# A change to a kernel

A Trainium2 kernel in raw Bass. Each change is traced through the code before it is run; then its result is given, and at the end why.

## The inputs

From the reference program:

~~~python
kernel_name = 'mk_hybrid_d2_jaxref_r8_e9b8e3'
~~~

The reference program's inputs, by name, type and shape:

~~~text
L0_attn_a_x: float32 [4, 1024, 128]
L0_attn_a_ln_gamma: float32 [128]
L0_attn_a_ln_beta: float32 [128]
L0_attn_a_W_up: float32 [128, 128]
L0_attn_a_b_up: float32 [128]
L0_attn_a_conv_w: float32 [64, 1, 3]
L0_attn_a_conv_b: float32 [64]
L0_attn_a_W_delta: float32 [64, 64]
L0_attn_a_b_delta: float32 [64]
L0_attn_a_W_B: float32 [64, 32]
L0_attn_a_W_C: float32 [64, 32]
L0_attn_a_A_log: float32 [64, 32]
L0_attn_a_D: float32 [64]
L0_attn_a_W_down: float32 [64, 128]
L0_attn_a_b_down: float32 [128]
L0_attn_b_W: float32 [128, 128]
L0_ffn_w_router: float32 [128]
L0_ffn_W_qkv: float32 [384, 128]
L0_ffn_W_out: float32 [128, 128]
L0_ffn_g1: float32 [128]
L0_ffn_g2: float32 [128]
L0_ffn_W1: float32 [341, 128]
L0_ffn_W2: float32 [341, 128]
L0_ffn_W3: float32 [128, 341]
L1_attn_a_WQ: float32 [128, 128]
L1_attn_a_WK: float32 [128, 128]
L1_attn_a_WV: float32 [128, 128]
L1_attn_a_WO: float32 [128, 128]
L1_attn_b_ln_g: float32 [128]
L1_attn_b_ln_b: float32 [128]
L1_attn_b_W_in: float32 [512, 128]
L1_attn_b_W_x: float32 [96, 256]
L1_attn_b_W_dt: float32 [256, 64]
L1_attn_b_b_dt: float32 [256]
L1_attn_b_W_out: float32 [128, 256]
L1_attn_b_conv_w: float32 [256, 1, 4]
L1_attn_b_conv_b: float32 [256]
L1_attn_b_A_log: float32 [256, 16]
L1_attn_b_D_param: float32 [256]
L1_attn_b_alpha: float32 [1]
L1_ffn_wqkv: float32 [2, 128, 1536]
L1_ffn_q_scale: float32 [2, 64]
L1_ffn_k_scale: float32 [2, 64]
L1_ffn_wo: float32 [2, 512, 128]
L1_ffn_ln_g: float32 [2, 128]
L1_ffn_ln_b: float32 [2, 128]
L1_ffn_w1: float32 [2, 128, 682]
L1_ffn_b1: float32 [2, 682]
L1_ffn_w2: float32 [2, 341, 128]
L1_ffn_b2: float32 [2, 128]
~~~

## The kernel

This version passes the check below. Parts that the changes do not touch are left out, as marked.

~~~python
from contextlib import ExitStack
import numpy as np
import concourse.bass as bass
from concourse import mybir
F32 = mybir.dt.float32
BF16 = mybir.dt.bfloat16
U32 = mybir.dt.uint32
ALU = mybir.AluOpType
ACT = mybir.ActivationFunctionType
AX_X = mybir.AxisListType.X
P = 128
D = 128
BATCH, SEQ = 4, 1024
TOK = BATCH * SEQ
TILES = TOK // P
TPB = SEQ // P
# ... lines 17 to 21 left out
        self.sem, self.base = sem, 0
    def at(self, n):
        return self.base + n
# ... lines 25 to 33 left out
def layernorm(k, second_eps=None, sp_first=None, turn=None):
# ... lines 35 to 38 left out
    stats, moments, added, rstd, shift, by_dve, by_act, taken = [k.count("ln_" + n) for n in names]
    turned = [k.count(f"ln_turned{u}") for u in range(2 * BATCH)] if turn else []
# ... lines 41 to 46 left out
    with ExitStack() as mem:
# ... lines 48 to 56 left out
        def place(u):
            return turn[0][:, (u // 2) * turn[1] + turn[2] + (u % 2) * BANK:][:, 0:BANK]
        block = mem.enter_context(nc.Block())
        @block.vector
        def _(dve):
# ... lines 62 to 88 left out
            if turn:
                for u in (4, 5):
                    dve.wait_ge(turned[u].sem, turned[u].at(1))
# ... lines 92 to 97 left out
        def _(act):
            def normal(u):
                q = u // 2
                act.wait_ge(shift.sem, shift.at(q + 1))
                for t in range(HALF * u, HALF * (u + 1)):
                    if second_eps is not None:
                        z = act.activation(k.ZZ[:, t, :], X[:, t, :], ACT.Identity, scale=RSTD2[:, t:t + 1], bias=SHIFT[:, t:t + 1])
                    else:
                        z = act.activation(Z[:, k.zindex(t), :], X[:, t, :], ACT.Identity, scale=RSTD[:, t:t + 1], bias=SHIFT[:, t:t + 1])
                z.then_inc(by_act.sem, 1)
            def take(u):
                act.wait_ge(turned[u].sem, turned[u].at(1))
# ... lines 110 to 113 left out
            elif turn:
# ... lines 115 to 124 left out
        if turn:
            @block.tensor
            def _(pe):
                for u in (0, 1, 2, 4, 5, 3, 6, 7):
# ... lines 129 to 134 left out
                    mm.then_inc(turned[u].sem, 1)
# ... lines 136 to 154 left out
    if turn:
        for t in turned:
            t.passed(1)
        taken.passed(2 * BATCH)
def scan(k, batches, halves_n, delta, du, parts, rows, stored, sel, a_col, fold, diag, u, out, gate, spare):
    nc = k.nc
    J, U = 16, 4
# ... lines 162 to 164 left out
    lane_in = [k.count(f"scan_lane_in{s}") for s in range(U)]
# ... lines 166 to 168 left out
    for s in credited:
        s.passed(U)
    runs = [(b, hf) for b in range(batches) for hf in range(halves_n)]
    with ExitStack() as mem:
# ... lines 173 to 188 left out
        def steps(eng, body, begin=None):
            for o in range(len(runs)):
                if begin:
                    begin(o)
                with eng.Fori(0, J // U - 2) as jj:
                    for s in range(U):
                        body(o, jj * U + s, s)
                for j in range(J - 2 * U, J):
                    body(o, j, j % U)
        @block.sync
        def _(sp):
            for s in credited:
                sp.sem_inc(s.sem, U)
            sp.wait_ge(*stored)
            def body(o, j, s):
                sp.wait_ge(input_up.sem, input_up.at(o * J + j - U + 1))
                for place, source in rows(runs[o][0], j):
                    sp.dma_start(b_lane[place, s % U, :], source).then_inc(lane_in[s % U].sem, 16)
# ... lines 207 to 248 left out
        def _(pool):
            def weigh_rest(o, j, s):
# ... lines 251 to 254 left out
                pool.tensor_tensor(weight[:, s % 2, MAIN:SEQ], state[s % U][:, MAIN:SEQ], c_rest[:, s % 2], ALU.mult).then_inc(
                    weighted_rest.sem, 1)
            def product(o, j, s):
                i = o * J + j
                pool.wait_ge(lane_in[s % U].sem, lane_in[s % U].at((i - s % U + U) * (16 * pieces // U)))
                pool.wait_ge(scanned.sem, scanned.at(i - 1))
                pool.tensor_tensor(inputs[:, s % 2], b_lane[:, s % U], du(*runs[o]), ALU.mult).then_inc(input_up.sem, 1)
# ... lines 262 to 269 left out
        def _(dve):
            def scan_step(o, j, s):
# ... lines 272 to 274 left out
                dve.tensor_tensor_scan(state[s % U], decay(s), inputs[:, s % 2], 0.0, ALU.mult, ALU.add).then_inc(
# ... lines 276 to 280 left out
            def body(o, j, s):
# ... lines 282 to 287 left out
                dve.tensor_tensor(weight[:, s % 2, 0:MAIN], state[s % U][:, 0:MAIN], two(2)[:, 0:MAIN], ALU.mult).then_inc(
# ... lines 289 to 296 left out
    for s in lane_in:
        s.passed(n * J // U * 16 * pieces)
def mamba_small(k):
    nc, w = k.nc, k.w
    DI, NS, KC = 64, 32, 3
    layernorm(k, second_eps=1e-5, sp_first=k.load_first)
    first_weights(k)
    A = k.arena
    FT = A[1]
    LEFT = k.arena_wide[:, 0:BATCH * (SEQ + KC - 1)].rearrange("p (b t) -> p b t", b=BATCH)
    R = A[3][0:DI].rearrange("p (b t) -> p b t", b=BATCH)
    DELTA = A[1].rearrange("p (b t) -> p b t", b=BATCH)
    U = A[0].rearrange("p (b t) -> p b t", b=BATCH)
    DU = A[2].rearrange("p (b t) -> p b t", b=BATCH)
    TMP = A[4].rearrange("p (s t) -> p s t", t=SEQ)
    PARTS = A[5].bitcast(BF16)[:, 0:BATCH * SEQ].rearrange("p (b t) -> p b t", b=BATCH)
    REST = A[5][:, 2 * SEQ:4 * SEQ].rearrange("p (s t) -> p s t", t=SEQ)
# ... lines 314 to 330 stand in the diff
    with nc.Block() as block:
        @block.sync
        def _(sp):
            sp.dma_start(selt[:, :], k.dram["c_sel1"]).then_inc(loaded.sem, 16)
            k.load_later(sp, later)
            sp.wait_ge(loaded.sem, loaded.at(16))
            for b in range(BATCH):
                sp.wait_ge(x_in.sem, x_in.at(b + 1))
                sp.dma_start(kept[b], XT[b][NPART:P, :]).then_inc(stored.sem, 16)
            sp.wait_ge(later.sem, later.at(k.later_loads))
        @block.tensor
        def _(pe):
            def free(item):
                kind, b = item
                if kind == "turn":
                    pe.wait_ge(normed.sem, normed.at(b + 1))
                elif kind == "left":
                    pe.wait_ge(left.sem, left.at(b + 2))
                elif kind == "right":
                    pe.wait_ge(right.sem, right.at(b + 1))
                elif kind == "x":
                    pe.wait_ge(x_in.sem, x_in.at(b + 1))
# ... lines 353 to 359 left out
            for n, item in enumerate(order):
                if n >= 4:
                    free(order[n - 4])
                kind, b = item
                place, normal = two(item), FT[:, b * SEQ:(b + 1) * SEQ]
                if kind == "turn":
                    for j in range(TPB):
                        mm = pe.transpose(place[:, P * j:P * (j + 1)], k.ZZ[:, b * TPB + j, :], k.ident)
                    mm.then_inc(turned.sem, 1)
                elif kind == "left":
                    pe.wait_ge(normed.sem, normed.at(b + 1))
                    product(place, w["up_left2"], normal).then_inc(left_up.sem, 1)
                elif kind == "right":
                    pe.wait_ge(normed.sem, normed.at(b + 1))
                    product(place[0:DI], w["W_up"][:, DI:2 * DI], normal).then_inc(right_up.sem, 1)
                elif kind == "x":
                    pe.wait_ge(u_up.sem, u_up.at(b + 1))
                    product(place, w["cb4"], U[0:DI, b, :]).then_inc(x_up.sem, 1)
                else:
                    pe.wait_ge(u_up.sem, u_up.at(b + 1))
                    product(place, w["delta2"], U[0:DI, b, :]).then_inc(d_up.sem, 1)
        @block.scalar
        def _(act):
            def norm(b):
                act.wait_ge(turned.sem, turned.at(b + 1))
                act.activation(FT[:, b * SEQ:(b + 1) * SEQ], two(("turn", b)), ACT.Identity, scale=w["ln_gamma"],
                               bias=w["ln_beta"]).then_inc(normed.sem, 1)
            def take_left(b):
                act.wait_ge(left_up.sem, left_up.at(b + 1))
                act.activation(LEFT[:, b, KC - 1:], two(("left", b)), ACT.Identity, bias=w["b_left2"]).then_inc(left.sem, 1)
            def gate(b):
                act.wait_ge(right_up.sem, right_up.at(b + 1))
                act.activation(R[:, b, :], two(("right", b))[0:DI], ACT.Silu, bias=w["b_right"]).then_inc(right.sem, 1)
            def channels(b):
                act.wait_ge(conv.sem, conv.at(KC * (b + 1)))
                act.activation(U[:, b, :], TMP[:, b], ACT.Silu, bias=w["conv_b2"]).then_inc(u_up.sem, 1)
            def take_x(b):
                act.wait_ge(x_up.sem, x_up.at(b + 1))
                act.wait_ge(added.sem, added.at(b + 1))
                act.activation(XT[b], two(("x", b)), ACT.Copy).then_inc(x_in.sem, 1)
            def sizes(b):
                act.wait_ge(d_up.sem, d_up.at(b + 1))
                act.activation(TMP[:, b], two(("d", b)), ACT.Abs, bias=w["b_delta2"]).then_inc(size.sem, 1)
            def decays(b):
                act.wait_ge(size.sem, size.at(b + 1))
                act.activation(TMP[:, b], TMP[:, b], ACT.Exp, scale=-1.0).then_inc(decay.sem, 1)
            act.wait_ge(left.sem, left.at(1))
            norm(0)
            norm(1)
# ... lines 409 to 436 stand in the diff
        @block.vector
        def _(dve):
            def convolve(b):
                acc = TMP[:, b]
                dve.wait_ge(left.sem, left.at(b + 2))
                dve.tensor_scalar(acc, LEFT[:, b, 0:SEQ], w["conv_w2"][:, 0:1], None, ALU.mult).then_inc(conv.sem, 1)
                for tap in range(1, KC):
                    dve.wait_ge(conv.sem, conv.at(KC * b + tap))
                    dve.scalar_tensor_tensor(out=acc, in0=LEFT[:, b, tap:tap + SEQ], scalar=w["conv_w2"][:, tap:tap + 1],
                                             in1=acc, op0=ALU.mult, op1=ALU.add).then_inc(conv.sem, 1)
            def positive(b):
                dve.wait_ge(size.sem, size.at(b + 1))
                dve.tensor_scalar(DELTA[:, b, :], two(("d", b)), w["b_delta2"], 0.0, ALU.add, ALU.max).then_inc(d_taken.sem, 1)
            def two_parts(b):
                s = b % 2
                dve.wait_ge(first.sem, first.at(b + 1))
                if b >= 2:
                    dve.wait_ge(done.sem, done.at(b - 1))
                dve.tensor_tensor(REST[0:NPART, s, :], XT[b][0:NPART], PARTS[0:NPART, b, :], ALU.subtract).then_inc(rest.sem, 1)
                dve.wait_ge(rest.sem, rest.at(b + 1))
                dve.tensor_copy(PARTS[NS:2 * NS, b, :], REST[NS:2 * NS, s, :])
                dve.tensor_copy(PARTS[2 * NS:NPART, b, :], REST[2 * NS:NPART, s, :]).then_inc(mid.sem, 1)
            def third_part(b):
                dve.wait_ge(mid.sem, mid.at(b + 1))
# ... lines 461 to 474 stand in the diff
            two_parts(2)
            positive(3)
            third_part(2)
            two_parts(3)
            third_part(3)
            for b in range(BATCH):
# ... lines 481 to 509 stand in the diff
         lambda b, j: [(slice(DI * n, DI * (n + 1)),
                        kept[b][bass.ds(j + 16 * n, 1)].rearrange("a t -> (a t)").partition_broadcast(DI)) for n in range(2)],
         (stored.sem, stored.at(16 * BATCH)),
         lambda j: selt[:, bass.ds(j * P, P)], lambda hf, j: w["A1"][:, bass.ds(j, 1)], w["fold"], lambda hf: w["D1"],
# ... lines 514 to 520 stand in the diff
    with nc.Block() as block:
        @block.tensor
        def _(pe):
            for b in range(len(batches)):
                if b >= 2:
                    pe.wait_ge(added.sem, added.at(b - 1))
                for j in range(TPB):
                    o = k.bank[2 * (b % 2) + j // 4][:, P * (j % 4):P * (j % 4 + 1)]
                    t = (b * TPB + j) * P
                    for n, (src, wt) in enumerate(zip(sources, weights)):
                        mm = pe.matmul(o, src[:, t:t + P], wt, start=n == 0, stop=n == len(sources) - 1)
                mm.then_inc(up.sem, 1)
        @block.vector
        def _(dve):
            for b, seq in enumerate(batches):
                x = k.X[:, seq * TPB:(seq + 1) * TPB, :]
                y = k.psum[:, 2 * (b % 2) * BANK:(2 * (b % 2) + 2) * BANK].rearrange("p (j d) -> p j d", d=D)
                dve.wait_ge(up.sem, up.at(b + 1))
                if scale is None:
                    dve.tensor_tensor(x, x, y, ALU.add).then_inc(added.sem, 1)
                else:
                    dve.scalar_tensor_tensor(out=x, in0=y, scalar=scale, in1=x, op0=ALU.mult,
                                             op1=ALU.add).then_inc(added.sem, 1)
    for s in (up, added):
        s.passed(len(batches))
def mamba_large(k):
    nc, w = k.nc, k.w
    HV, KC, NS = 2, 4, 16
# ... lines 549 to 551 left out
    PAIR = 2
# ... lines 553 to 560 left out
    def quad(a):
        return a.rearrange("p (h b t) -> p h b t", h=HV, b=PAIR)
    U, DELTA, DU, R = (quad(k.arena[n]) for n in (0, 1, 2, 3))
    LEFT = k.arena_wide[:, 0:HV * PAIR * (SEQ + KC - 1)].rearrange("p (h b t) -> p h b t", h=HV, b=PAIR)
    TMP = quad(k.arena[4])
    REST = k.arena6.rearrange("p (s t) -> p s t", t=SEQ)
    PARTS = k.arena[5].bitcast(BF16)[:, 0:PAIR * SEQ].rearrange("p (b t) -> p b t", b=PAIR)
    kept = nc.dram_tensor("scan_rows_large", (BATCH, NS, SEQ), F32).ap()
    stored = k.count("m7_stored")
    for pair in range(BATCH // PAIR):
        prepare(k, pair, FT, LEFT, XW, SW, U, R, DELTA, DU, TMP, REST, PARTS, HV, PAIR, GAP, NPART, NS,
                kept[pair * PAIR:(pair + 1) * PAIR], stored, loaded)
        scan(k, PAIR, HV, lambda b, hf: DELTA[:, hf, b, :], lambda b, hf: DU[:, hf, b, :],
             lambda b, c: PARTS[0:NPART, b, c * BANK:(c + 1) * BANK],
             lambda b, j: [(slice(0, P), kept[pair * PAIR + b][bass.ds(j, 1)].rearrange("a t -> (a t)").partition_broadcast(P))],
             (stored.sem, stored.at(16 * PAIR * (pair + 1))),
             lambda j: selt[:, bass.ds(j * P, P)], lambda hf, j: w["A7"][:, hf, bass.ds(j, 1)], k.ident,
             lambda hf: w["D7"][:, hf, :], lambda b, hf, c: U[:, hf, b, c * BANK:(c + 1) * BANK],
             lambda b, hf: R[:, hf, b, :], lambda b, hf: R[:, hf, b, :],
             [k.arena[5][:, n * SEQ:(n + 1) * SEQ] for n in (2, 3)])
        project_back(k, [R[:, hf].rearrange("p b t -> p (b t)") for hf in range(HV)],
                     [w["w7_outT"][:, hf, :] for hf in range(HV)], range(pair * PAIR, (pair + 1) * PAIR), w["alpha"])
    mem.close()
def prepare(k, pair, FT, LEFT, XW, SW, U, R, DELTA, DU, TMP, REST, PARTS, HV, PAIR, GAP, NPART, NS, kept, stored, loaded):
    nc, w, bank, psum = k.nc, k.w, k.bank, k.psum
    KC = 4
    names = ("resid", "turned", "normed", "weights", "cleared", "spread", "left_up", "left", "conv", "u", "right_up", "right",
             "x_up", "x_in", "d_up", "size", "decay", "log", "d_taken", "delta", "first", "rest", "mid", "parts")
    (resid, turned, normed, weights, cleared, spread, left_up, left, conv, u_up, right_up, right,
     x_up, x_in, d_up, size, decay, log, d_taken, delta_up, first, rest, mid, done) = [k.count("m7_" + n) for n in names]
    XT = REST[:, 2:2 + PAIR, :]
    order = [("turn", b) for b in range(BATCH)] if pair == 0 else []
    for b in range(PAIR):
        order += [(kind, HV * b + hf) for kind in ("left", "right") for hf in range(HV)]
    order += [("x", 0), ("d", 0), ("d", 1), ("x", 1), ("d", 2), ("d", 3)]
    def two(item):
        s = order.index(item) % 4
        return psum[:, 2 * s * BANK:(2 * s + 2) * BANK]
    with nc.Block() as block:
        @block.sync
        def _(sp):
# ... lines 602 to 606 left out
            for b in range(PAIR):
                sp.wait_ge(x_in.sem, x_in.at(b + 1))
                sp.dma_start(kept[b], XT[NPART:NPART + NS, b, :]).then_inc(stored.sem, 16)
        @block.tensor
        def _(pe):
            def free(item):
                kind, i = item
                if kind == "turn":
                    pe.wait_ge(normed.sem, normed.at(i + 1))
                elif kind == "left":
                    pe.wait_ge(left.sem, left.at(i + 2))
                elif kind == "right":
                    pe.wait_ge(right.sem, right.at(i + 1))
                elif kind == "x":
                    pe.wait_ge(x_in.sem, x_in.at(i + 1))
# ... lines 622 to 624 left out
            def turn(b, place):
                for j in range(TPB):
                    mm = pe.transpose(place[:, P * j:P * (j + 1)], k.ZZ[:, b * TPB + j, :], k.ident)
                mm.then_inc(turned.sem, 1)
            def project(b, q, place):
                if pair == 0:
                    pe.wait_ge(normed.sem, normed.at(b + 1))
                for c in range(2):
                    at = (pair * PAIR + b) * SEQ + c * BANK
                    mm = pe.matmul(place[:, c * BANK:(c + 1) * BANK], w["w7_inT"][:, q * P:(q + 1) * P], FT[:, at:at + BANK], start=True, stop=True)
                return mm
            def of_channels(b, place):
                pe.wait_ge(u_up.sem, u_up.at(HV * (b + 1)))
                if pair == 0:
                    pe.wait_ge(weights.sem, weights.at(3))
                for c in range(2):
                    for hf in range(HV):
                        mm = pe.matmul(place[:, c * BANK:(c + 1) * BANK], XW[:, hf, :], U[:, hf, b, c * BANK:(c + 1) * BANK],
                                       start=hf == 0, stop=hf == HV - 1)
                mm.then_inc(x_up.sem, 1)
            def steps(n, place):
                b, hf = n // HV, n % HV
                pe.wait_ge(x_in.sem, x_in.at(b + 1))
# ... lines 648 to 652 left out
                mm.then_inc(d_up.sem, 1)
            for n, item in enumerate(order):
                if n >= 4:
                    free(order[n - 4])
                kind, i = item
                if kind == "turn":
                    turn(i, two(item))
                elif kind == "left":
                    project(i // HV, i % HV, two(item)).then_inc(left_up.sem, 1)
                elif kind == "right":
                    project(i // HV, HV + i % HV, two(item)).then_inc(right_up.sem, 1)
# ... lines 664 to 668 left out
        def _(act):
            def sizes(b):
                for hf in range(HV):
                    n = HV * b + hf
                    act.wait_ge(d_up.sem, d_up.at(n + 1))
                    act.activation(TMP[:, hf, b, :], two(("d", n)), ACT.Abs, bias=w["b7_dt"][:, hf:hf + 1]).then_inc(size.sem, 1)
# ... lines 675 to 679 left out
            for b in range(PAIR):
                for hf in range(HV):
                    n = HV * b + hf
                    act.wait_ge(right_up.sem, right_up.at(n + 1))
                    act.activation(R[:, hf, b, :], two(("right", n)), ACT.Silu).then_inc(right.sem, 1)
                for hf in range(HV):
                    if b == PAIR - 1 and hf == HV - 1:
                        sizes(0)
                    n = HV * b + hf
                    act.wait_ge(conv.sem, conv.at(KC * (n + 1)))
                    act.activation(U[:, hf, b, :], TMP[:, hf, b, :], ACT.Silu, bias=w["conv7_b"][:, hf:hf + 1]).then_inc(u_up.sem, 1)
            for b in range(PAIR):
                if b:
                    sizes(b)
# ... lines 694 to 697 left out
                for hf in range(HV):
                    n = HV * b + hf
                    act.wait_ge(decay.sem, decay.at(n + 1))
                    act.activation(TMP[:, hf, b, :], TMP[:, hf, b, :], ACT.Ln, bias=1.0).then_inc(log.sem, 1)
        @block.vector
        def _(dve):
            dve.memset(LEFT[:, :, :, 0:KC - 1], 0.0).then_inc(left.sem, 1)
            if pair == 0:
                for b in range(BATCH):
                    dve.wait_ge(turned.sem, turned.at(b + 1))
                    dve.wait_ge(resid.sem, resid.at(b + 1))
                    dve.tensor_scalar(FT[:, b * SEQ:(b + 1) * SEQ], two(("turn", b)), w["ln7_g"], w["ln7_b"], ALU.mult, ALU.add).then_inc(normed.sem, 1)
            def take_x(b):
                dve.wait_ge(x_up.sem, x_up.at(b + 1))
                dve.tensor_copy(XT[:, b, :], two(("x", b))).then_inc(x_in.sem, 1)
            def convolve(n):
                b, hf = n // HV, n % HV
                dve.wait_ge(left_up.sem, left_up.at(n + 1))
                dve.tensor_copy(LEFT[:, hf, b, KC - 1:], two(("left", n))).then_inc(left.sem, 1)
                dve.wait_ge(left.sem, left.at(n + 2))
                acc, taps = TMP[:, hf, b, :], w["conv7_w"][:, hf, :]
                dve.tensor_scalar(acc, LEFT[:, hf, b, 0:SEQ], taps[:, 0:1], None, ALU.mult).then_inc(conv.sem, 1)
                for tap in range(1, KC):
                    dve.wait_ge(conv.sem, conv.at(KC * n + tap))
                    dve.scalar_tensor_tensor(out=acc, in0=LEFT[:, hf, b, tap:tap + SEQ], scalar=taps[:, tap:tap + 1],
                                             in1=acc, op0=ALU.mult, op1=ALU.add).then_inc(conv.sem, 1)
            for n in range(HV * PAIR - 1):
                convolve(n)
            take_x(0)
            convolve(HV * PAIR - 1)
            def positive(b):
                for hf in range(HV):
                    n = HV * b + hf
                    dve.wait_ge(size.sem, size.at(n + 1))
                    dve.tensor_scalar(DELTA[:, hf, b, :], two(("d", n)), w["b7_dt"][:, hf:hf + 1], 0.0, ALU.add, ALU.max).then_inc(d_taken.sem, 1)
            def two_parts(b):
                dve.wait_ge(first.sem, first.at(b + 1))
                dve.tensor_tensor(REST[0:NPART, b, :], XT[0:NPART, b, :], PARTS[0:NPART, b, :], ALU.subtract).then_inc(rest.sem, 1)
                dve.wait_ge(rest.sem, rest.at(b + 1))
                dve.tensor_copy(PARTS[GAP:2 * GAP, b, :], REST[GAP:2 * GAP, b, :])
                dve.tensor_copy(PARTS[2 * GAP:NPART, b, :], REST[2 * GAP:NPART, b, :]).then_inc(mid.sem, 1)
            def third_part(b):
                dve.wait_ge(mid.sem, mid.at(b + 1))
                dve.tensor_tensor(PARTS[2 * GAP:NPART, b, :], REST[2 * GAP:NPART, b, :], PARTS[2 * GAP:NPART, b, :], ALU.subtract).then_inc(done.sem, 1)
            def sum_up(b):
                for hf in range(HV):
                    n = HV * b + hf
# ... lines 745 to 752 stand in the diff
            third_part(0)
            sum_up(0)
            positive(1)
            two_parts(1)
            third_part(1)
            sum_up(1)
        @block.gpsimd
        def _(pool):
            if pair == 0:
                for b in range(BATCH):
                    pool.tensor_tensor(k.xpart(b), k.xpart(b), k.zpart(b), ALU.add).then_inc(resid.sem, 1)
                pool.memset(SW, 0.0).then_inc(cleared.sem, 1)
# ... lines 765 to 774 stand in the diff
        weights.passed(3)
        cleared.passed(1)
        spread.passed(64)
    for s in (x_up, x_in, first, rest, mid, done):
        s.passed(PAIR)
    for s in (left_up, u_up, right_up, right, d_up, size, decay, log, d_taken, delta_up):
        s.passed(HV * PAIR)
    left.passed(HV * PAIR + 1)
    conv.passed(KC * HV * PAIR)
def in_pairs(eng, n, step, reach=2):
# ... lines 785 to 790 left out
def band_attention(k):
# ... lines 792 to 795 left out
    layernorm(k, turn=(ZT, stride, WIN))
    names = ("qw", "q", "scores", "peak", "probs", "pt", "pts", "o", "inverse", "relu", "added", "cleared", "resid")
    qw, q_up, scores, peak, probs, pt, pts, o_up, inverse, relu, added, cleared, resid = [k.count("band_" + n) for n in names]
    credited = (q_up, pts, relu, added, pt, o_up, inverse)
    with ExitStack() as mem:
# ... lines 801 to 830 left out
        with nc.Block() as block:
# ... lines 832 to 871 left out
            def _(act):
# ... lines 873 to 882 left out
                def step(i, s, ahead, before):
# ... lines 884 to 886 left out
                    act.activation(PR[:, s, WIN:WIN + KEYS], bank[2 + s][:, 0:KEYS], ACT.Exp, bias=low[:, s:s + 1],
# ... lines 888 to 919 left out
            def _(pool):
                for b in range(BATCH):
                    add = pool.tensor_tensor(k.xpart(b), k.xpart(b), k.zpart(b), ALU.add)
                add.then_inc(resid.sem, 1)
def causal_attention(k):
# ... lines 925 to 948 left out
    layernorm(k, turn=(FT, SEQ, 0), sp_first=clear_first)
    inverses = nc.dram_tensor("causal_inverses", (IN, SEQ), F32).ap()
    kept = nc.dram_tensor("causal_parts", (2, BATCH, P, PARTS, SEQ), BF16).ap()
    names = ("qk_up", "first", "second", "left", "third", "v_up", "v_in", "fed", "s1_up", "s1_free", "s2_up", "probs",
             "pv", "vs_in", "o_in", "sums_out", "inverse", "sums_in", "capped", "peak", "split", "zeroed", "inv_kept", "divided", "ready", "packed")
    (qk_up, first, second, left, third, v_up, v_in, fed, s1_up, s1_free, s2_up, probs, pv, vs_in, o_in, sums_out,
# ... lines 955 to 958 left out
    with ExitStack() as mem:
# ... lines 960 to 971 left out
        def load_round(sp, r, s):
            for m in range(2):
# ... lines 974 to 976 left out
                for a in range(PARTS):
                    for c in range(PARTS):
                        rows = slice((a * PARTS + c) * HD, (a * PARTS + c + 1) * HD)
# ... lines 980 to 990 left out
        second_units, after = [], {}
# ... lines 992 to 1005 left out
        def ring_steps(out, more):
            steps = []
            if more:
                ahead = soon if more > 1 else []
                steps = scoring[LEAD:] + ahead[0:2] + [("turn", 0)] + ahead[2:]
# ... lines 1011 to 1031 left out
        with nc.Block() as block:
            @block.sync
            def _(sp):
# ... lines 1035 to 1061 left out
                def invert(r):
                    sp.wait_ge(o_in.sem, o_in.at(r + 1))
                    for hh in range(IN):
                        strip = slice(STRIP * hh, STRIP * (hh + 1))
# ... lines 1066 to 1070 left out
                    for hh in range(IN):
                        sp.dma_start(INV[STRIP * hh:STRIP * hh + HD, :], inverses[hh].partition_broadcast(HD)).then_inc(sums_in.sem, 16)
# ... lines 1073 to 1097 left out
            def _(pool):
# ... lines 1099 to 1124 left out
                def values(r):
# ... lines 1126 to 1128 left out
                    rr = slice(r, r + 1) if isinstance(r, int) else bass.ds(r, 1)
# ... lines 1130 to 1138 left out
                def body(r, s, before, more, b, g):
# ... lines 1140 to 1153 left out
                    if more:
                        turn = b + 1 + (1 if s == 0 and before else 0)
                        split_maxima(r + 1, start + steps.index(("turn", 0)), s, (peaks_in[s].sem, peaks_in[s].at(turn * 16 * PARTS)))
# ... lines 1157 to 1165 left out
            def _(pe):
                pe.wait_ge(ready.sem, ready.at(1))
                for i, (c, m) in enumerate(CH):
                    if i >= 4:
                        pe.wait_ge(left.sem, left.at(i - 3))
# ... lines 1171 to 1184 left out
                def ring_step(step, n, r, s, g):
# ... lines 1186 to 1199 left out
                    elif kind == "turn":
# ... lines 1201 to 1234 left out
                pe.wait_ge(left.sem, left.at(len(CH)))
# ... lines 1236 to 1239 left out
                for n, step in enumerate(scoring + [("turn", 0)]):
# ... lines 1241 to 1270 left out
            def _(act):
                def part_two(i):
                    c, m = CH[i]
                    act.wait_ge(left.sem, left.at(i + 1))
# ... lines 1275 to 1304 left out
            def _(dve):
                for i, (c, m) in enumerate(CH):
# ... lines 1307 to 1309 left out
                    dve.tensor_tensor(REST[:, i % 2, :], bank[i % 4], parts[c // 2 % SPACES][:, m, 0, (c % 2) * BANK:][:, 0:BANK],
                                      ALU.subtract).then_inc(left.sem, 1)
# ... lines 1312 to 1316 left out
                def ring_step(step, n, r, b, g):
# ... lines 1318 to 1330 left out
                    elif kind == "turn":
# ... lines 1332 to 1344 left out
                for n, step in enumerate(scoring + [("turn", 0)] + soon):
# ... lines 1346 to 1433 left out
def local_tables(k, sp):
# ... lines 1435 to 1440 left out
    for depth in range(2):
        for m, name in enumerate(("q_scale", "k_scale")):
            row = d["L1_ffn_" + name][depth]
            sp.dma_start(scales[depth][:, 0, m, :], row.partition_broadcast(P)).then_inc(loaded.sem, 16)
            sp.dma_start(scales[depth][:, 1, m, 0:half], row[half:HD].partition_broadcast(P)).then_inc(loaded.sem, 16)
            sp.dma_start(scales[depth][:, 1, m, half:HD], row[0:half].partition_broadcast(P)).then_inc(loaded.sem, 16)
# ... lines 1447 to 1452 left out
def local_attention(k, depth, units):
# ... lines 1454 to 1458 left out
    A = k.arena
# ... lines 1460 to 1463 left out
     probs, pt_up, pt_in, o_up, inv_in, o_in, ot_up, ot_in, y_up, added, ready2, held, tq_up) = counts = [k.count("local_" + n) for n in names]
# ... lines 1465 to 1469 left out
     probs, pt_up, pt_in, o_up, inv_in, o_in, ot_up, ot_in, y_up, added, ready2, held, tq_up) = counts = [
# ... lines 1471 to 1474 left out
    def cut(i, first, shape):
        n = int(np.prod(shape))
        flat = A[i][:, first:first + n]
# ... lines 1478 to 1504 left out
    def in_steps(eng, step, after={}):
# ... lines 1506 to 1549 left out
    def tensor(pe):
# ... lines 1551 to 1577 left out
        def masks(i, j):
            pe.wait_ge(pt_in.sem, pt_in.at(i))
            pe.sem_inc(held.sem, 1)
            for n in range(2):
                for r in range(2):
                    part = slice(64 * r, 64 * r + 64)
                    o = bank[3 + r][64 * n:64 * n + 64, :].rearrange("p (c t) -> p c t", c=PAIRS)
                    rows = MASK[part, min(j, 1), n, :].unsqueeze(1).broadcast_to([64, PAIRS, P])
                    pe.matmul(o, k.identb[part, part], rows, start=True, stop=False, skip_group_check=True)
        def scores(i, s):
# ... lines 1588 to 1590 left out
            for c in range(PAIRS):
                for n in range(2):
                    for r in range(2):
                        rows = slice(64 * r, 64 * r + 64)
# ... lines 1595 to 1623 left out
        def output(i, turned):
            pe.wait_ge(ot_in.sem, ot_in.at(i + 1))
            pe.wait_ge(added.sem, added.at(i))
            pe.wait_ge(h_in.sem, h_in.at(turned))
# ... lines 1628 to 1671 left out
    def scalar(act):
# ... lines 1673 to 1698 left out
        def exponential(i, s):
            act.wait_ge(peak.sem, peak.at(i + 1))
            act.wait_ge(pt_up.sem, pt_up.at(i - 1))
            for h in range(HEADS):
                e = act.activation(PR[:, s, h, :], two(3)[:, h * P:(h + 1) * P], ACT.Exp, bias=LOW[:, s, h:h + 1])
# ... lines 1704 to 1736 left out
    def vector(dve):
        def rotate(i, s4, part):
# ... lines 1739 to 1742 left out
            def table(a, lo, hi):
                t = TABLE[:, bass.ds(j, 1), a, :, lo:hi].rearrange("p a m d -> p (a m) d")
                return t.unsqueeze(2).broadcast_to([P, 2, HEADS, hi - lo])
# ... lines 1746 to 1766 left out
        def normal(i, s):
# ... lines 1768 to 1772 left out
            dve.tensor_tensor(OS.rearrange("p (b h) d -> p b h d", b=2), o[:, :, :, 0:HD],
                              inv.unsqueeze(3).broadcast_to([P, 2, PAIRS, HD]), ALU.mult).then_inc(o_in.sem, 1)
# ... lines 1775 to 1825 left out
    def gpsimd(pool):
        def combine(i, s4):
# ... lines 1828 to 1832 left out
            pool.tensor_tensor(heads, heads, RN[:, s4, :].unsqueeze(2).broadcast_to([P, 2 * HEADS, HD]), ALU.mult).then_inc(
# ... lines 1834 to 1840 left out
        def norm(i, s4):
            pool.wait_ge(cs_in.sem, cs_in.at(i + 1))
            pool.tensor_tensor(COS[s4], COS[s4], SIN[s4], ALU.add).then_inc(ready2.sem, 1)
            power(i, s4)
            pool.wait_ge(ready2.sem, ready2.at(i + 1))
            pool.wait_ge(rn_in.sem, rn_in.at(2 * i + 2))
            heads = COS[s4].rearrange("p (h d) -> p h d", d=HD)
            pool.tensor_tensor(heads, heads, RN[:, s4, :].unsqueeze(2).broadcast_to([P, 2 * HEADS, HD]), ALU.mult).then_inc(
                rot.sem, 1)
        def clear():
            pool.memset(A[5][:, 0:2080], 1.0).then_inc(ones_in.sem, 1)
        def start():
            power(0, 0)
            combine(0, 0)
            norm(1, 1)
        def step(i, s4, ahead, before):
            if ahead > 1:
                norm(i + 2, (s4 + 2) % RING)
# ... lines 1859 to 1863 left out
    stage.added, stage.v_in = added, v_in
# ... lines 1865 to 1886 left out
def gated_units(k, depth, attention):
# ... lines 1888 to 1894 left out
    A = k.arena
# ... lines 1896 to 1898 left out
    GL = A[3][:, 2048:3072].rearrange("p (s t) -> p s t", s=2)
    PROD = A[4][:, 0:2 * NC * BANK].rearrange("p (s c t) -> p s c t", s=2, c=NC)
# ... lines 1901 to 1907 left out
    stats, moments, rstd, hn, t_up, hnt, ag_up, gelu, prod, y_up, added, held = counts = [k.count("units_" + n) for n in names]
# ... lines 1909 to 1914 left out
    stats, moments, rstd, hn, t_up, hnt, ag_up, gelu, prod, y_up, added, held = counts = [c.part(n) for c, n in zip(counts, lengths)]
# ... lines 1916 to 1940 left out
    def tensor(pe):
        def turn(u, s):
# ... lines 1943 to 1967 left out
        def steps(after):
            for u in range(UNITS):
# ... lines 1970 to 1976 left out
                if ahead:
                    turn(u + 1, 1 - s)
# ... lines 1979 to 1988 left out
        part.turn_first, part.product_first, part.steps = lambda: turn(0, 0), lambda: product(0, 0, 0), steps
        return part
    def scalar(act):
        def affine(u, s):
            act.wait_ge(t_up.sem, t_up.at(u + 1))
            act.wait_ge(ag_up.sem, ag_up.at(NC * (u - 1)))
            act.activation(HNT[:, s, :], bank[2], ACT.Identity, scale=w["ln"][:, 0:1], bias=w["ln"][:, 1:2]).then_inc(hnt.sem, 1)
        def gate(u, s, c):
# ... lines 1997 to 2000 left out
            act.activation(GL[0:r, (s + c) % 2, :], bank[sums(s + c) + 1][0:r, :], ACT.Gelu,
                           bias=w["b1"][0:r, 1, c:c + 1]).then_inc(gelu.sem, 1)
# ... lines 2003 to 2101 left out
    stage.added = added
    return stage
def routed_ffn(k):
# ... lines 2105 to 2114 left out
    A = k.arena
    FT = A[0]
    layernorm(k, turn=(FT, SEQ, 0))
    HOTR = A[1][:, 0:T * SEQ].rearrange("p (t s) -> p t s", t=T)
    HOTT = A[1][:, T * SEQ:2 * T * SEQ].rearrange("p (t j r) -> p t j r", t=T, j=TPB)
    IOTA = A[2][:, 0:SEQ]
    SCORE = A[2][0:BATCH, SEQ:3 * SEQ].rearrange("p (s t) -> p s t", s=2)
    MASK = A[2][:, 3 * SEQ:3 * SEQ + BANK // 2].bitcast(BF16)
    QB = A[3].rearrange("p (b h q) -> p b h q", b=BATCH, h=HEADS)
    E = A[4][:, 0:BATCH * BANK].rearrange("p (b c t) -> p b c t", b=BATCH, c=TOP)
    PT = A[5][0:CAP, :].rearrange("p (b c r) -> p b c r", b=BATCH, c=HEADS // 2)
    at = [0]
# ... lines 2127 to 2151 left out
    with nc.Block() as block:
        @block.sync
        def _(sp):
            d = k.dram
            sp.dma_start(IOTA, d["c_iota"].partition_broadcast(P)).then_inc(c["loaded"].sem, 16)
# ... lines 2157 to 2160 left out
        def _(pool):
            for b in range(BATCH):
                inc(pool.tensor_tensor(k.xpart(b), k.xpart(b), k.zpart(b), ALU.add), "resid")
# ... lines 2164 to 2169 left out
        def _(pe):
# ... lines 2171 to 2241 left out
            for b in range(BATCH):
# ... lines 2243 to 2246 left out
                rows = slice(CAP * (b % PER), CAP * (b % PER + 1))
# ... lines 2248 to 2284 left out
        def _(dve):
# ... lines 2286 to 2288 left out
            for r in range(CAP // TOP):
                cur, new = SCORE[:, r % 2, :], SCORE[:, (r + 1) % 2, :]
                part = slice(r * TOP, (r + 1) * TOP)
# ... lines 2292 to 2301 left out
            for i in range(PER):
                rows = slice(i * CAP, (i + 1) * CAP)
# ... lines 2304 to 2317 left out
            for b in range(BATCH):
                inc(dve.tensor_tensor(QB[:, b], QT[:, b * CAP:(b + 1) * CAP].unsqueeze(1).broadcast_to([P, HEADS, CAP]),
                                      HEADMASK.unsqueeze(2).broadcast_to([P, HEADS, CAP]), ALU.mult), "qb")
            for b in range(BATCH):
# ... lines 2322 to 2325 left out
                inc(dve.tensor_tensor(E[:, b], s, PEAK[:, b, :].unsqueeze(2).broadcast_to([P, TOP, CAP]), ALU.subtract), "soft")
            for b in range(BATCH):
# ... lines 2328 to 2332 left out
                inc(dve.tensor_tensor(E[:, b], E[:, b], INV[:, b, :].unsqueeze(2).broadcast_to([P, TOP, CAP]), ALU.mult), "e")
# ... lines 2334 to 2367 left out
def load(k):
    nc, d, w = k.nc, k.dram, k.w
    loads = []
    def keep(name, shape, *pairs, dt=F32):
        t = k.mem.enter_context(nc.sbuf_tensor("w_" + name, list(shape), dt))
        w[name] = t[tuple(slice(None) for _ in shape)]
        for into, source in pairs:
            loads.append((w[name] if into is None else t[into], source))
        return t
    def col(ap):
        return ap.rearrange("(p a) -> p a", a=1)
    def dup(name, ap):
        keep(name, (P, 1), ((slice(0, 64),), col(ap)), ((slice(64, 128),), col(ap)))
# ... lines 2381 to 2388 left out
    keep("up_left2", (P, P), ((slice(None), slice(0, 64)), d[a + "W_up"][:, 0:64]),
         ((slice(None), slice(64, 128)), d[a + "W_up"][:, 0:64]))
# ... lines 2391 to 2393 left out
    keep("b_right", (64, 1), (None, col(d[a + "b_up"][64:128])))
    cw = d[a + "conv_w"].rearrange("d a c -> d (a c)")
    keep("conv_w2", (P, 3), ((slice(0, 64),), cw), ((slice(64, 128),), cw))
    dup("conv_b2", d[a + "conv_b"])
    dup("b_delta2", d[a + "b_delta"])
    keep("delta2", (64, P), ((slice(None), slice(0, 64)), d[a + "W_delta"]), ((slice(None), slice(64, 128)), d[a + "W_delta"]))
    keep("cb4", (64, P), *[((slice(None), slice(32 * r, 32 * r + 32)), d[a + n])
                           for r, n in enumerate(("W_C", "W_C", "W_C", "W_B"))])
    al = d[a + "A_log"].rearrange("d (n j) -> n d j", n=2)
    keep("A1", (P, 16), ((slice(0, 64),), al[0]), ((slice(64, 128),), al[1]))
# ... lines 2404 to 2411 stand in the diff
    keep_later(k, keep, loads, col)
    FIRST = BATCH + 1
    assert loads[FIRST - 1][0] is w["ident"]
    loaded = k.count("loaded")
    with nc.Block() as block:
        @block.sync
        def _(sp):
            for into, source in loads[:FIRST]:
                sp.dma_start(into, source).then_inc(loaded.sem, 16)
            sp.wait_ge(loaded.sem, loaded.at(16 * FIRST))
# ... lines 2422 to 2474 left out
def store(k):
    stored = k.count("stored")
    out = k.out.rearrange("b s d -> (b s) d").rearrange("(t p) d -> p t d", p=P)
    with k.nc.Block() as block:
        @block.sync
        def _(sp):
            for b in range(BATCH):
                part = slice(b * TPB, (b + 1) * TPB)
# ... lines 2483 to 2486 left out
def keep_later(k, keep, loads, col):
    d, w = k.dram, k.w
    k.turn = turn = []
    natural = k.arena6
    at = [0]
    def turned(source, *pairs):
# ... lines 2493 to 2496 left out
        turn.append((place, pairs or None))
        return len(turn) - 1
    def into(n, *pairs):
        turn[n] = (turn[n][0], pairs)
    full = slice(None)
    if {2, 4} & set(STAGES):
        f = "L0_ffn_"
        keep("qkvT", (P, 3 * D))
        for i, r in halves(3 * D, P):
            into(turned(d[f + "W_qkv"][i:i + r, :]), (w["qkvT"][:, i:i + r], full))
        keep("f_outT", (P, D))
        into(turned(d[f + "W_out"]), (w["f_outT"], full))
        DFF = d[f + "W1"].shape[0]
        keep("f_upT", (P, 2, DFF))
        for m, name in enumerate(("W1", "W2")):
            for i, r in halves(DFF, P):
                into(turned(d[f + name][i:i + r, :]), (w["f_upT"][:, m, i:i + r], full))
        keep("f_downT", (P, 3, D))
        for n, (i, r) in enumerate(halves(DFF, P)):
            into(turned(d[f + "W3"][:, i:i + r]), (w["f_downT"][0:r, n, :], full))
# ... lines 2517 to 2525 left out
    if 7 in STAGES:
        f = "L1_attn_b_"
        keep("w7_inT", (P, 4 * P))
        for i, r in halves(4 * P, P):
            into(turned(d[f + "W_in"][i:i + r, :]), (w["w7_inT"][:, i:i + r], full))
# ... lines 2531 to 2533 left out
        for hf in range(2):
            into(turned(d[f + "W_x"][:, hf * P:(hf + 1) * P]), (w["w7_dtin"][:, hf, :], slice(0, 64)),
                 *[(w["bc7"][:, m, hf, 32 * r:32 * r + 16], slice(64 + 16 * m, 80 + 16 * m)) for m in range(2) for r in range(3)])
            into(turned(d[f + "W_out"][:, hf * P:(hf + 1) * P]), (w["w7_outT"][:, hf, :], full))
        keep("w7_dtT", (64, 2 * P))
        for i, r in halves(2 * P, P):
            into(turned(d[f + "W_dt"][i:i + r, :]), (w["w7_dtT"][:, i:i + r], full))
        def column2(ap):
            return [((full, slice(hf, hf + 1)), col(ap[hf * P:(hf + 1) * P])) for hf in range(2)]
# ... lines 2543 to 2550 left out
        keep("alpha", (P, 1), (None, d[f + "alpha"].partition_broadcast(P)))
# ... lines 2552 to 2560 left out
def turn_weights(k):
    nc, w = k.nc, k.w
    up, out, clear = k.count("turn_up"), k.count("turn_out"), k.count("turn_clear")
    if not k.turn:
        return
    with nc.Block() as block:
        @block.tensor
        def _(pe):
            for n, (place, _) in enumerate(k.turn):
# ... lines 2570 to 2574 left out
        def _(dve):
# ... lines 2576 to 2587 left out
            for n, (place, pairs) in enumerate(k.turn):
# ... lines 2589 to 2598 left out
def more_constants_attention(c, bf16):
# ... lines 2600 to 2628 left out
    c["c_ranks"] = bf16(np.broadcast_to(np.where(rank >= np.arange(64)[None, None], 0.0, MASKED), (P, 8, 64)).reshape(P, 512))
    c["c_heads"] = (np.arange(P)[:, None] // 8 == np.arange(16)[None]).astype(f32)
def build(nc, dram, out):
# ... lines 2632 to 2634 left out
    with ExitStack() as mem:
# ... lines 2636 to 2667 left out
        k.zpart = lambda b: k.Zpad[:, b * (TPB + 1) + 1:(b + 1) * (TPB + 1), :]
        k.xpart = lambda b: k.X[:, b * TPB:(b + 1) * TPB, :]
        big = mem.enter_context(nc.sbuf_tensor("arena", [P, 6 * TOK + 16], F32))
        k.big = big
        k.arena = [big[:, (i * TOK + (16 if i > 2 else 0)):][:, 0:TOK] for i in range(6)]
# ... lines 2673 to 2717 left out
~~~

## The check

Each version is built for the chip and then run in the instruction-level simulator with its race detector on. The run must end, and the outputs must be finite and agree with the reference within bounds. A version can fail by a data race, a semaphore race, a deadlock, NaN or inf, wrong values, a read of memory that it has not written, or a refusal by the build. The simulator fills memory that was never written with NaN and refuses most reads of bytes that still belong to an earlier tile.

## Change 1, to the kernel above

~~~diff
--- before.py
+++ after.py
@@ -314,17 +314,17 @@
     XT = [k.zpart(b).rearrange("p j d -> p (j d)") for b in range(BATCH)]
     NPART = 3 * NS
     psum = k.psum
-    names = ("bias", "added", "turned", "normed", "left_up", "left", "conv", "u", "right_up", "right", "x_up", "x_in", "d_up",
+    names = ("added", "turned", "normed", "left_up", "left", "conv", "u", "right_up", "right", "x_up", "x_in", "d_up",
              "size", "d_taken", "first", "rest", "mid", "parts", "decay", "log", "delta", "stored")
-    (bias_in, added, turned, normed, left_up, left, conv, u_up, right_up, right, x_up, x_in, d_up,
+    (added, turned, normed, left_up, left, conv, u_up, right_up, right, x_up, x_in, d_up,
      size, d_taken, first, rest, mid, done, decay, log, delta_up, stored) = [k.count("m1_" + n) for n in names]
     kept = nc.dram_tensor("scan_rows_small", (BATCH, NS, SEQ), F32).ap()
     mem = ExitStack()
     selt = mem.enter_context(nc.sbuf_tensor("m1_sel", [NPART, 16 * P], BF16))
     loaded, later = k.count("m1_sel_in"), k.count("later")
-    order = [("turn", 0), ("turn", 1), ("left", 0), ("turn", 2), ("left", 1), ("right", 0), ("x", 0), ("d", 0),
-             ("left", 2), ("turn", 3), ("right", 1), ("x", 1), ("d", 1), ("left", 3), ("right", 2), ("x", 2), ("d", 2),
-             ("right", 3), ("x", 3), ("d", 3)]
+    order = [("turn", 0), ("turn", 1), ("left", 0), ("turn", 2), ("left", 1), ("turn", 3), ("left", 2), ("x", 0), ("left", 3),
+             ("d", 0), ("right", 0), ("x", 1), ("d", 1), ("right", 1), ("right", 2), ("x", 2), ("d", 2), ("right", 3),
+             ("x", 3), ("d", 3)]
     def two(item):
         s = order.index(item) % 4
         return psum[:, 2 * s * BANK:(2 * s + 2) * BANK]
@@ -409,28 +409,29 @@
             take_left(0)
             norm(2)
             take_left(1)
+            norm(3)
+            channels(0)
+            take_left(2)
+            channels(1)
+            take_x(0)
+            take_left(3)
+            sizes(0)
             gate(0)
-            channels(0)
-            take_x(0)
-            take_left(2)
-            norm(3)
-            channels(1)
-            sizes(0)
+            channels(2)
+            take_x(1)
+            sizes(1)
             gate(1)
-            take_x(1)
-            take_left(3)
-            sizes(1)
             gate(2)
-            channels(2)
+            channels(3)
             take_x(2)
             sizes(2)
             gate(3)
-            channels(3)
+            decays(0)
+            decays(1)
             take_x(3)
-            for b in range(BATCH - 1):
-                decays(b)
-            sizes(BATCH - 1)
-            decays(BATCH - 1)
+            decays(2)
+            sizes(3)
+            decays(3)
             for b in range(BATCH):
                 act.wait_ge(decay.sem, decay.at(b + 1))
                 act.activation(TMP[:, b], TMP[:, b], ACT.Ln, bias=1.0).then_inc(log.sem, 1)
@@ -461,14 +462,15 @@
                 dve.tensor_tensor(PARTS[2 * NS:NPART, b, :], REST[2 * NS:NPART, b % 2, :], PARTS[2 * NS:NPART, b, :],
                                   ALU.subtract).then_inc(done.sem, 1)
             dve.memset(LEFT[:, :, 0:KC - 1], 0.0).then_inc(left.sem, 1)
+            dve.memset(A[3][DI:DI + 1, :], 1.0)
             convolve(0)
             convolve(1)
+            convolve(2)
             positive(0)
-            convolve(2)
+            convolve(3)
             two_parts(0)
             positive(1)
             third_part(0)
-            convolve(3)
             two_parts(1)
             positive(2)
             third_part(1)
@@ -481,29 +483,15 @@
                 dve.wait_ge(d_taken.sem, d_taken.at(b + 1))
                 dve.wait_ge(log.sem, log.at(b + 1))
                 dve.tensor_tensor(DELTA[:, b, :], DELTA[:, b, :], TMP[:, b], ALU.add).then_inc(delta_up.sem, 1)
-            dve.wait_ge(delta_up.sem, delta_up.at(BATCH))
-            dve.tensor_tensor(DU[:, BATCH - 1, :], DELTA[:, BATCH - 1, :], U[:, BATCH - 1, :], ALU.mult)
+                dve.wait_ge(delta_up.sem, delta_up.at(b + 1))
+                dve.tensor_tensor(DU[:, b, :], DELTA[:, b, :], U[:, b, :], ALU.mult)
         @block.gpsimd
         def _(pool):
-            bias = w["b_down_row"].unsqueeze(1).broadcast_to([P, TPB, D])
-            def residual(b):
-                pool.tensor_tensor(k.zpart(b), k.zpart(b), bias, ALU.add).then_inc(bias_in.sem, 1)
-                pool.wait_ge(bias_in.sem, bias_in.at(b + 1))
+            for b in range(BATCH):
                 pool.tensor_tensor(k.xpart(b), k.xpart(b), k.zpart(b), ALU.add).then_inc(added.sem, 1)
-            def first_part(b):
+            for b in range(BATCH):
                 pool.wait_ge(x_in.sem, x_in.at(b + 1))
                 pool.tensor_copy(PARTS[0:NPART, b, :], XT[b][0:NPART]).then_inc(first.sem, 1)
-            residual(0)
-            residual(1)
-            residual(2)
-            first_part(0)
-            residual(3)
-            for b in range(1, BATCH):
-                first_part(b)
-            pool.wait_ge(conv.sem, conv.at(KC * BATCH))
-            for b in range(BATCH - 1):
-                pool.wait_ge(delta_up.sem, delta_up.at(b + 1))
-                pool.tensor_tensor(DU[:, b, :], DELTA[:, b, :], U[:, b, :], ALU.mult)
     later_weights(k)
     scan(k, BATCH, 1, lambda b, hf: DELTA[:, b, :], lambda b, hf: DU[:, b, :],
          lambda b, c: PARTS[0:NPART, b, c * BANK:(c + 1) * BANK],
@@ -514,7 +502,7 @@
          lambda b, hf, c: U[:, b, c * BANK:(c + 1) * BANK], lambda b, hf: R[:, b, :], lambda b, hf: R[:, b, :],
          [k.zpart(b).rearrange("p j d -> p (j d)") for b in range(2)])
     mem.close()
-    project_back(k, [R.rearrange("p b t -> p (b t)")], [w["W_down"]])
+    project_back(k, [A[3][0:DI + 1]], [w["W_down_b"]])
 def project_back(k, sources, weights, batches=range(BATCH), scale=None):
     nc = k.nc
     up, added = k.count("back_up"), k.count("back_added")
@@ -745,8 +733,9 @@
                     dve.wait_ge(d_taken.sem, d_taken.at(n + 1))
                     dve.wait_ge(log.sem, log.at(n + 1))
                     dve.tensor_tensor(DELTA[:, hf, b, :], DELTA[:, hf, b, :], TMP[:, hf, b, :], ALU.add).then_inc(delta_up.sem, 1)
-                dve.wait_ge(delta_up.sem, delta_up.at(HV * (b + 1)))
-                dve.tensor_tensor(DU[:, 1, b, :], DELTA[:, 1, b, :], U[:, 1, b, :], ALU.mult)
+                for hf in range(HV):
+                    dve.wait_ge(delta_up.sem, delta_up.at(HV * b + hf + 1))
+                    dve.tensor_tensor(DU[:, hf, b, :], DELTA[:, hf, b, :], U[:, hf, b, :], ALU.mult)
             positive(0)
             two_parts(0)
             take_x(1)
@@ -765,10 +754,6 @@
             for b in range(PAIR):
                 pool.wait_ge(x_in.sem, x_in.at(b + 1))
                 pool.tensor_copy(PARTS[0:NPART, b, :], XT[0:NPART, b, :]).then_inc(first.sem, 1)
-            pool.wait_ge(conv.sem, conv.at(KC * HV * PAIR))
-            for b in range(PAIR):
-                pool.wait_ge(delta_up.sem, delta_up.at(HV * b + 1))
-                pool.tensor_tensor(DU[:, 0, b, :], DELTA[:, 0, b, :], U[:, 0, b, :], ALU.mult)
     if pair == 0:
         for s in (resid, turned, normed):
             s.passed(BATCH)
@@ -2404,8 +2389,7 @@
     keep("D1col", (64, 1), (None, col(d[a + "D"])))
     keep("D1", (P, 64))
     keep("fold", (P, 64), (None, d["c_fold"]))
-    keep("W_down", (64, P), (None, d[a + "W_down"]))
-    keep("b_down_row", (P, P), (None, d[a + "b_down"].partition_broadcast(P)))
+    keep("W_down_b", (65, P), (slice(0, 64), d[a + "W_down"]), (slice(64, 65), d[a + "b_down"].rearrange("(a d) -> a d", a=1)))
     keep("minus_half", (P, TILES))
     k.minus_half = w["minus_half"]
     LATER = len(loads)
~~~

### Trace

1. The diff, hunk by hunk.
   - Names: `bias` is dropped from the `m1_` semaphores. `order` keeps 20 items but is rearranged, so PSUM slots (`order.index(item) % 4`, two banks each) change.
   - ACT queue: `norm(3)`, the `take_left`, `channels`, `gate`, `sizes` and `decays` calls are reordered.
   - DVE queue: `memset(A[3][DI:DI + 1, :], 1.0)` is added, and `convolve(2)` and `convolve(3)` move earlier.
   - DVE and Pool tails: all four `DU` products go to DVE. Pool loses the bias add, the `conv` wait and its `DU` products.
   - `project_back` takes `A[3][0:65]` and `W_down_b`.
   - `prepare`: both halves of `DU` go to DVE, and Pool loses its `conv` wait.
   - `load`: `W_down` and `b_down_row` become `W_down_b`, [65, 128].

2. New slots by index: t0 s0, t1 s1, L0 s2, t2 s3, L1 s0, t3 s1, L2 s2, x0 s3, L3 s0, d0 s1, r0 s2, x1 s3, d1 s0, r1 s1, r2 s2, x2 s3, d2 s0, r3 s1, x3 s2, d3 s3. Each item frees the item four earlier. L1 (4) waits `normed` 1, and L2 (6) waits `left` 2. r0 (10) frees L2, so `left` 4; the memset supplies 1, so `take_left(2)` brings 4. x1 (11) frees x0 through `x_in` 1. d1 (12) waits `left` 5, and d3 (19) frees x2 through `x_in` 3. The `free` branch for "d" is left out, so r1, d2 and r3 each carry an unseen wait on a d item. Each printed wait names the reader of the slot's old contents.

3. Can the queues lock? ACT reaches `take_x(0)` after `channels(1)`. x0 on PE needs `normed` 3 and `u_up` 1, both earlier on ACT. `take_left(3)` needs L3, which needs `normed` 4, and `norm(3)` is already issued. `sizes(0)` needs d0 (9), and `gate(0)` needs r0 (10). `channels(2)` needs `conv` 9, which DVE reaches before `positive(0)`. `channels(3)` needs `conv` 12: `convolve(3)` follows `positive(0)`, which needs only `size` 1. `take_x(2)` needs x2 (15), with `x_in` 2 and `u_up` 3. `take_x(3)` needs x3 (18), with `right` 3 and `u_up` 4. `sizes(3)` needs d3, with `x_in` 3. The printed waits form no cycle.

4. Does `TMP` survive? `TMP[:, b]` is the convolution sum, then the Abs result, then the Exp. `sizes(b)` waits `d_up` b+1; PE's d item waited `u_up` b+1, which `channels(b)` raises after reading `TMP[:, b]`. `decays(2)` before `sizes(3)` needs only `size` 3. The chain through `u_up` holds it.

5. Does A[1] survive? The lines are `FT = A[1]` and `DELTA = A[1].rearrange("p (b t) -> p b t", b=BATCH)`, so batch b's normalised input and its `DELTA` are the same bytes, columns 1024b to 1024b+1023 on 128 partitions.
   - Readers of `FT[b]`: the left item and the right item, through `normal = FT[:, b * SEQ:(b + 1) * SEQ]`.
   - Writer: `positive(b)`, `dve.tensor_scalar(DELTA[:, b, :], two(("d", b)), ...)`, behind only `dve.wait_ge(size.sem, size.at(b + 1))`.
   - In the old order right b stood before d b for every b: (5, 7), (10, 12), (14, 16), (17, 19). The Trainium skill's tensor engine page says matmuls start and complete in program order, so `d_up` b+1 implied that right b had finished reading. That carried to DVE through `size`.
   - In the new order d0 is 9 and r0 is 10; d1 is 12 and r1 is 13. For batches 2 and 3 right still comes first (14 before 16, 17 before 19).

6. Batch 0 by hand. PE finishes d0, and `d_up` becomes 1. ACT runs `sizes(0)`, and `size` becomes 1. DVE, past `convolve(2)`, leaves its wait and writes A[1][:, 0:1024]. PE meanwhile issues r0 after `left` 4 and `normed` 1, both already met, and streams A[1][:, 0:1024] into `place[0:DI]`.
   Is there an edge from r0 to `positive(0)`? r0 raises only `right_up`. Its consumer is `gate(0)`, which ACT runs after `sizes(0)`, so `size` 1 says nothing about r0. `convolve(0)` to `convolve(2)` on DVE wait on `left` and `conv`, neither of them raised after r0. Is there an edge the other way? r0 does not wait on `d_taken`; its freed item is L2. So an SBUF write by DVE and a read by PE are unordered in both directions.

7. Batch 1. r1 frees d0, whose unseen wait can concern only batch 0. `positive(1)` waits `size` 2, raised after d1 (12), and r1 (13) follows it. DVE first passes `two_parts(0)`, which waits `first` 1, raised by Pool from `x_in` 1; `take_x(0)` precedes `gate(1)` on ACT. Nothing orders r1's read of A[1][:, 1024:2048] before `positive(1)`. It is the same fault a second time.

8. `DU` is A[2], and `arena_wide` is defined on unseen lines; if it covers A[2], `LEFT` shares those bytes. Pool's removed `conv` 12 wait is replaced: DVE's `DU` writes wait `log` b+1, and ACT's Ln loop comes after `channels(3)`, which waited `conv` 12. In `prepare`, the second half on DVE already followed all of DVE's convolutions; the first half now does too, with `log` waited and its own `delta_up` value (`HV * b + hf + 1`) waited before each product.

9. The ones row: A[3] partition 64, while `R` uses partitions 0 to 63, so `gate` and the scan's output leave it alone. The memset is fp32 on DVE and starts on a quadrant boundary. Where `k.ZZ` lies is left out, so an overlap with that row cannot be settled. `project_back` then contracts over 65 rows: `W_down_b` has rows 0:64 from `W_down` and row 64 from `b_down`, giving the product plus the bias. Two loads replace two loads, so the counts from `len(loads)` stay the same.

10. Pool now adds `zpart` into `xpart` and raises `added` for each batch. `take_x` waits `added` b+1 before overwriting `zpart`. With the bias row in the matmul the sum is unchanged in substance.

11. Weighing: the queues should run to the end and the bias algebra is right. The fault is the missing order between PE's r0 read of `FT` batch 0 and DVE's `positive(0)` write of `DELTA` batch 0, repeated for batch 1. It follows from the wait graph on every schedule, whichever access happens to win. Wrong numbers would appear only if DVE overtook PE, so the race detector should be the first to object.

Verdict before the run: it fails with a data race (chance of passing: 5 in 100).

### Result

The version failed with a data race.

~~~text
RaceCondition: Single-core race (core 0)
WRITE(arena) without proper synchronization with prior op READ(arena) which is PE instruction #45, but this WRITE is only synchronized with PE instructions through #44.
Prior Instruction I-470 :  PE Matmult wait:S[m1_normed]>=1 out=[dt.float32@psum_set+2048:[[4096, 64], [1, 512]]] in=[dt.float32@arena_set+4096:[[24592, 128], [1, 512]], dt.float32@w_W_up_set+64:[[128, 128], [1, 64]]] start_tensor_calc=True stop_tensor_calc=True tile_size=(128, 64) tile_position=(0, 0) 
Current Instruction I-604 : DVE TensorScalarPtr wait:S[m1_size]>=1 out=[dt.float32@arena_set+4096:[[24592, 128], [1, 1024]]] in=[dt.float32@psum_set+1024:[[4096, 128], [1, 1024]], dt.float32@w_b_delta2_set:[[1, 128], [1, 1]], 0] op0=AluOpType.add reverse0=False op1=AluOpType.max reverse1=False apply_transpose=False is_tensor_scalar_addr=False is_scalar_tensor_tensor=False is_tensor_tensor_scan=False negate_second_output=False  update:S[m1_d_taken]++1
~~~

## Trying a fix

Steps 5 to 7 already found this. PE instruction #45, I-470, is r0 reading `arena_set+4096` behind `m1_normed`; DVE's I-604 is `positive(0)`, waiting only for `m1_size`, with PE known through #44. `positive(1)` repeats it. DVE must wait for each batch's `right_up`; this keeps the new orders.

~~~diff
--- before.py
+++ after.py
@@ -448,4 +448,5 @@
             def positive(b):
                 dve.wait_ge(size.sem, size.at(b + 1))
+                dve.wait_ge(right_up.sem, right_up.at(b + 1))
                 dve.tensor_scalar(DELTA[:, b, :], two(("d", b)), w["b_delta2"], 0.0, ALU.add, ALU.max).then_inc(d_taken.sem, 1)
             def two_parts(b):
~~~

`right_up` b+1 completes right b's read before `positive(b)` overwrites it, and PE raises the counts in order. r0 needs `left` 4, raised without `positive(0)`. r1 likely needs `d_taken` 1, which `positive(0)` gives; r2 and r3 need `right` 1 and 2. No cycle shows, and no count changes. The remaining risk is a hidden fault in the `DU` tail, the 65-row product or the left-out scan lines; it looks small. Chance of passing: 88 in 100.

The patched version passed the check.

The pass confirms that waiting for `right_up` b+1 orders right b's read before `positive(b)`, with no deadlock; nothing was run on a chip. "DVE must wait for each batch's `right_up`" is too wide: batches 2 and 3 were ordered already, so their waits add nothing. The patch cures the fault and gives up only the overlap in batches 0 and 1. Waiting for `right` b+1 there would also do. The forecast's "likely" on `d_taken` 1 guesses at the left-out `free` branch.

## Why change 1 failed

An overwrite by another engine must be ordered after the last read of the old contents, here by a semaphore raised no earlier than that read's end. Before the change right 0 stood at 5 and d0 at 7, and the Trainium skill's tensor engine page says that matmuls start and complete in program order, so `d_up` covered the read.

On a chip (not run) the bytes would be equally unordered; the skill's architecture page calls unsynced access to the same memory a real hazard. Harm depends on DVE overtaking PE.

The trace in hindsight. The verdict was right. Steps 5 and 6 decided it.

Step 2 is false in "r1, d2 and r3 each carry an unseen wait on a d item". r3 is index 17 and frees index 13, r1, through the printed `right` 2; only r1 (13 frees d0 at 9) and d2 (16 frees d1 at 12) do.

The failing run settles the pair in step 6. It does not report step 7's batch 1 race, which the printed waits support; the patched version closes both with one line, so no run tested batch 1 alone. Step 9 left `k.ZZ` open and step 8 left `arena_wide` open, both on left-out lines; the patched version passes with the ones row and the `DU` tails unchanged, which gives no reason to suspect either.

To carry over. When a PE issue order is rearranged and one buffer is reused under two names, check for each overwrite that its wait, or an earlier wait on its queue, rests on a PE matmul, transpose or drain issued no earlier than the last PE read of the old contents.
